# A change to a kernel

A Trainium2 kernel in Tile for eight cores. Each change is traced through the code before it is run; then its result is given, and at the end why.

## The inputs

From the reference program:

~~~python
kernel_name = 'mk_decoder_postln_d1_seqx_r4_56c701'
~~~

The reference program's inputs, by name, type and shape, before any split over the cores:

~~~text
x: bfloat16 [1, 2048, 256]
ctx_1024: bfloat16 [1, 1601, 256]
L0_attn_Wq: bfloat16 [64, 256]
L0_attn_Wk: bfloat16 [64, 256]
L0_attn_Wv: bfloat16 [64, 256]
L0_attn_Wo: bfloat16 [256, 64]
L0_xattn_Wq: bfloat16 [256, 1024]
L0_xattn_Wkv: bfloat16 [256, 2048]
L0_xattn_Wout: bfloat16 [1024, 256]
L0_xattn_bout: bfloat16 [256]
L0_ffn_w1_w: bfloat16 [1024, 256]
L0_ffn_w1_s: bfloat16 [1024]
L0_ffn_w2_w: bfloat16 [1024, 256]
L0_ffn_w2_s: bfloat16 [1024]
L0_ffn_h1_w: bfloat16 [1024, 1024]
L0_ffn_h1_s: bfloat16 [1024]
L0_ffn_h2_w: bfloat16 [1024, 1024]
L0_ffn_h2_s: bfloat16 [1024]
L0_ffn_w3_w: bfloat16 [256, 1024]
L0_ffn_w3_s: bfloat16 [256]
~~~

## The kernel

This version passes the check below.

~~~python
import numpy as np
import concourse.bass as bass
import concourse.tile as tile
from concourse import mybir
from concourse.expressions import smin
BF = mybir.dt.bfloat16
F32 = mybir.dt.float32
AF = mybir.ActivationFunctionType
OP = mybir.AluOpType
ET = mybir.EngineType
AX = ("core_a", "core_b", "hbm")
NCTX = 1601
D = 256
H = 1024
ROWS = 256
EXW = 72
def input_shard_spec():
    return {"x": (None, AX, None), "L0_xattn_Wkv": (AX, None)}
def _table():
    t = np.zeros((8, 16), np.float32)
    for r in range(8):
        t[r, 0:8] = np.arange(8) < r
        t[r, 8] = -float(256 * r - min(256 * r, NCTX - 256))
        t[r, 9] = float(NCTX - 256 * r)
    return t
def kernel(tc, ins, outs):
    nc = tc.nc
    out = outs[0]
    x, ctx = ins["x"], ins["ctx_1024"]
    wq, wk, wv, wo = (ins["L0_attn_W" + c] for c in "qkvo")
    xwkv, xwout, xbout = ins["L0_xattn_Wkv"], ins["L0_xattn_Wout"], ins["L0_xattn_bout"]
    w1, w2, h1, h2, w3 = (ins["L0_ffn_%s_w" % n] for n in ("w1", "w2", "h1", "h2", "w3"))
    s1, s2, sh1, sh2, s3 = (ins["L0_ffn_%s_s" % n] for n in ("w1", "w2", "h1", "h2", "w3"))
    table = nc.inline_tensor(_table(), name="rank_table")
    with (
        tc.sbuf_pool(name="sb", bufs=1) as sb,
        tc.psum_pool(name="ps", bufs=1) as pp,
        tc.manual_schedule(engines={ET.PE, ET.Activation, ET.DVE, ET.Pool, ET.SP}),
    ):
        def bank(i, name, dt=F32):
            return pp.tile([128, 512 if dt == F32 else 1024], dt, name=name, tag="b%d" % i, bufs=1)
        def T(shape, dt, name, **kw):
            return sb.tile(shape, dt, name=name, **kw)
        def transpose(dst, src, n=128):
            nc.tensor.transpose(dst, src, ident[:, 0:n])
        dif = T([128, 2, ROWS], F32, "dif")
        nc.gpsimd.iota(dif[:], pattern=[[-128, 2], [1, ROWS]], base=0, channel_multiplier=-1,
                       allow_small_or_imprecise_dtypes=True)
        xo = T([128, 2, D], BF, "xo")
        nc.sync.dma_start(out=xo[:], in_=x[0].rearrange("(j p) d -> p j d", p=128))
        wn = T([128, 3, D], BF, "wn")
        for i, w in enumerate((wk, wv, wq)):
            nc.sync.dma_start(out=wn[0:64, i, :], in_=w[:, :])
        xwv = T([128, H], BF, "xwv")
        nc.sync.dma_start(out=xwv[0:32, :], in_=xwkv[:, H : 2 * H])
        xwo = T([128, 8, D], BF, "xwo")
        nc.sync.dma_start(out=xwo[:], in_=xwout[:, :].rearrange("(b p) d -> p b d", p=128))
        won = T([128, 2, 128], BF, "won")
        nc.sync.dma_start(out=won[:, :, 0:64], in_=wo[:, :].rearrange("(j p) k -> p j k", p=128))
        bo = T([128, D], BF, "bo")
        nc.gpsimd.memset(bo[:], 0.0)
        nc.sync.dma_start(out=bo[0:1, :], in_=xbout[None, :])
        scn = T([128, 128], BF, "scn")
        nc.gpsimd.memset(scn[:], 0.0)
        for i, s in enumerate((s1, s2, sh1, sh2)):
            nc.sync.dma_start(out=scn[8 * i : 8 * i + 8, :], in_=s.rearrange("(b p) -> b p", p=128))
        s3b = T([128, D], BF, "s3b")
        nc.sync.dma_start(out=s3b[:], in_=s3[None, :].to_broadcast([128, D]))
        zt = T([128, 512], BF, "zt")
        nc.vector.memset(zt[:], 0.0)
        eps = T([128, 1], F32, "eps")
        nc.vector.memset(eps[:], 1e-5)
        junk = T([128, 1], F32, "junk")
        nc.scalar.activation(junk[:], eps[:], AF.Exp)
        pid = nc.scalar.partition_id()
        tab = T([128, 16], F32, "tab")
        nc.scalar.dma_start(out=tab[:], in_=table[bass.ds(pid, 1), :].to_broadcast([128, 16]))
        ctxa = T([128, 2, D], BF, "ctxa")
        nc.scalar.dma_start(out=ctxa[:], in_=ctx[0, bass.ds(smin(pid * 256, NCTX - 256), 256), :].rearrange(
            "(j p) d -> p j d", p=128))
        nc.vector.memset(wn[64:128], 0.0)
        ident = T([128, 128], BF, "ident")
        nc.vector.tensor_scalar(ident[:], dif[:, 0, 0:128], 0.0, None, op0=OP.is_equal)
        kf = T([128, 2, 128], BF, "kf")
        nc.vector.memset(kf[:, :, 64:128], 0.0)
        vo = T([128, 2, 65], BF, "vo")
        nc.vector.memset(vo[:, :, 64:65], 1.0)
        nc.vector.memset(xwv[32:64, :], 0.0)
        nc.gpsimd.memset(xwv[64:128, :], 0.0)
        imask = T([128, 8, 128], BF, "imask")
        nc.vector.memset(imask[:], 0.0)
        c128 = T([128, 128], BF, "c128")
        nc.vector.memset(c128[:], 1.0 / 128)
        ones = T([128, 256], BF, "ones")
        nc.vector.memset(ones[:], 1.0)
        nc.vector.memset(won[:, :, 64:128], 0.0)
        xwvT = T([128, 384], BF, "xwvT")
        nc.vector.memset(xwvT[:, 256:384], 0.0)
        woT = T([65, D + 1], BF, "woT")
        nc.vector.memset(woT[:], 0.0)
        nc.vector.memset(woT[64:65, D : D + 1], 1.0)
        cmask = T([128, 384], BF, "cmask")
        ex = T([128, 8, EXW], BF, "ex")
        M = T([128, 2, D], BF, "M")
        every = [T([128, 8, D], BF, "every%d" % j) for j in range(2)]
        pw = bank(7, "pw")
        def warm(n, cols=128):
            for _ in range(n):
                nc.tensor.matmul(pw[:, 0:cols], zt[:, 0:128], zt[:, 0:cols], start=True, stop=True)
        with tc.collective(
            replica_groups=[list(range(8))], shared_outs=[ex[:], M[:]], sems=2
        ) as cc:
            warm(4, 512)
            xoT = T([128, 2, ROWS], BF, "xoT")
            wT = T([128, 3, 2, 64], BF, "wT")
            px_ = [bank(k, "px_%d" % k, BF) for k in range(2)]
            for k in range(2):
                for j in range(2):
                    transpose(px_[k][:, j * 128 : j * 128 + 128], xo[:, j, k * 128 : k * 128 + 128])
            pwT = [bank(2 + i, "pwT%d" % i, BF) for i in range(3)]
            for i in range(2):
                for k in range(2):
                    transpose(pwT[i][:, k * 64 : k * 64 + 64], wn[:, i, k * 128 : k * 128 + 128], 64)
            nc.vector.tensor_copy(xoT[:, 0, :], px_[0][:, 0:256])
            nc.scalar.copy(wT[:, 0].rearrange("p k c -> p (k c)"), pwT[0][:, 0:128])
            nc.scalar.copy(xoT[:, 1, :], px_[1][:, 0:256])
            nc.vector.tensor_copy(wT[:, 1].rearrange("p k c -> p (k c)"), pwT[1][:, 0:128])
            for k in range(2):
                transpose(pwT[2][:, k * 64 : k * 64 + 64], wn[:, 2, k * 128 : k * 128 + 128], 64)
            warm(2)
            pk, pv = bank(5, "pk"), bank(6, "pv")
            for j in range(2):
                o = pk[:, j * 64 : j * 64 + 64]
                nc.tensor.matmul(o, c128[:], ones[:, 0:64], start=True, stop=False)
                for k in range(2):
                    nc.tensor.matmul(o, xoT[:, k, j * 128 : j * 128 + 128], wT[:, 0, k, :],
                                     start=False, stop=(k == 1))
            for j in range(2):
                for k in range(2):
                    nc.tensor.matmul(pv[:, j * 64 : j * 64 + 64], xoT[:, k, j * 128 : j * 128 + 128],
                                     wT[:, 1, k, :], start=(k == 0), stop=(k == 1))
            negone = T([128, 1], F32, "negone")
            nc.gpsimd.memset(negone[:], -1.0)
            ke = T([128, 128], F32, "ke")
            nc.scalar.activation(ke[:], pk[:, 0:128], AF.Exp, bias=negone[:])
            nc.scalar.copy(wT[:, 2].rearrange("p k c -> p (k c)"), pwT[2][:, 0:128])
            rm = T([128, 2], BF, "rm")
            nc.vector.tensor_copy(vo[:, :, 0:64], pv[:, 0:128].rearrange("p (j c) -> p j c", j=2))
            nc.vector.tensor_scalar(rm[:], dif[:, :, 0], tab[:, 8:9], None, op0=OP.is_le)
            nc.vector.scalar_tensor_tensor(kf[:, :, 0:64], ke[:].rearrange("p (j c) -> p j c", j=2), 1.0,
                                           pk[:, 0:128].rearrange("p (j c) -> p j c", j=2),
                                           op0=OP.min, op1=OP.max)
            pq = bank(0, "pq")
            for k in range(2):
                nc.tensor.matmul(pq[0:64, 0:256], wT[:, 2, k, :], xoT[:, k, :], start=(k == 0), stop=False)
            nc.tensor.matmul(pq[0:64, 0:256], c128[:, 0:64], ones[:], start=False, stop=True)
            cperm = ctxa[:].rearrange("p j (c b) -> p j b c", b=2)
            psum_c = bank(1, "psum_c")
            for b in range(2):
                for j in range(2):
                    nc.tensor.matmul(psum_c[:, b : b + 1], cperm[:, j, b], rm[:, j : j + 1],
                                     start=(j == 0), stop=(j == 1))
            pS = bank(2, "pS")
            for j in range(2):
                nc.tensor.matmul(pS[:, 0:65], kf[:, j, :], vo[:, j, :], start=(j == 0), stop=(j == 1))
            pay = T([128, EXW], BF, "pay")
            nc.vector.memset(pay[:], 0.0)
            nc.vector.tensor_copy(pay[:, 66:68], psum_c[:, 0:2])
            nc.vector.tensor_copy(pay[:, 0:65], pS[:, 0:65])
            nc.gpsimd.tensor_tensor(imask[:, :, 0:64], ident[:, 0:64].unsqueeze(1).to_broadcast([128, 8, 64]),
                                    tab[:, 0:8].unsqueeze(2).to_broadcast([128, 8, 64]), op=OP.mult)
            cc.remote_dma_broadcast_einops(ex[:], pay[:], remote_sem=cc.sems[0], repeat="R p f -> S p R f")
            cc.wait_inc(cc.sems[0], 16, acquire=[ex[:]])
            pxw = bank(3, "pxw", BF)
            for ib in range(8):
                transpose(pxw[:, ib * 32 : ib * 32 + 32], xwv[:, ib * 128 : ib * 128 + 128], 32)
            nc.scalar.copy(xwvT[:, 0:256], pxw[:, 0:256])
            qT = T([128, ROWS], BF, "qT")
            nc.gpsimd.memset(qT[:], 0.0)
            qe = T([64, 256], F32, "qe")
            nc.scalar.activation(qe[:], pq[0:64, 0:256], AF.Exp, bias=negone[0:64])
            nc.scalar.activation(junk[:], eps[:], AF.Sqrt)
            pkT = bank(4, "pkT", BF)
            for j in range(2):
                transpose(pkT[:, j * 128 : j * 128 + 128], kf[:, j, :])
            kT = T([128, ROWS], BF, "kT")
            nc.vector.tensor_copy(kT[:], pkT[:, 0:256])
            nc.vector.scalar_tensor_tensor(qT[0:64, :], qe[:], 1.0, pq[0:64, 0:256], op0=OP.min, op1=OP.max)
            nc.vector.tensor_scalar(cmask[:, 0:256], dif[:, 0, 0:256], 0.0, None, op0=OP.is_ge)
            nc.vector.tensor_scalar(cmask[:, 256:384], dif[:, 0, 0:128], 0.0, None, op0=OP.is_ge)
            pw_ = bank(6, "pw_", BF)
            for j in range(2):
                transpose(pw_[:, j * 128 : j * 128 + 128], won[:, j, :])
            pa = bank(5, "pa")
            nc.tensor.matmul(pa[:, 0:256], kT[:, 0:128], qT[:], start=True, stop=True)
            nc.tensor.matmul(pa[:, 256:384], kT[:, 128:256], qT[:, 128:256], start=True, stop=True)
            aT = T([128, 384], BF, "aT")
            nc.vector.tensor_tensor(aT[:], pa[:, 0:384], cmask[:], op=OP.mult)
            nc.vector.tensor_copy(woT[0:64, 0:D], pw_[0:64, 0:D])
            sel = T([128, 2, ROWS], BF, "sel")
            nc.gpsimd.tensor_scalar(sel[:], dif[:], tab[:, 8:9], None, op0=OP.is_equal)
            pM = bank(3, "pM")
            for ib in range(8):
                nc.tensor.matmul(pM[:, 0:256], xwvT[:, ib * 32 : ib * 32 + 128], xwo[:, ib, :],
                                 start=(ib == 0), stop=(ib == 7))
            mine = T([32, D], BF, "mine")
            nc.scalar.copy(mine[:], pM[0:32, 0:256])
            cc.remote_dma_broadcast_einops(M[:], mine[:], remote_sem=cc.sems[1],
                                           repeat="R (q b) d -> S (R q) b d", sizes={"b": 2})
            cc.wait_inc(cc.sems[1], 16, acquire=[M[:]])
        w1T = T([128, 2, H], BF, "w1T")
        w2T = T([128, 2, H], BF, "w2T")
        h1T = T([128, 8, H], BF, "h1T")
        h2T = T([128, 8, H], BF, "h2T")
        w3T = T([128, 8, D], BF, "w3T")
        for c in range(2):
            sl = slice(c * 512, (c + 1) * 512)
            for w, wT_ in ((w1, w1T), (w2, w2T)):
                nc.sync.dma_start_transpose(out=wT_[:, :, sl], in_=w[sl, :])
        for w, wT_ in ((h1, h1T), (h2, h2T)):
            for c in range(2):
                sl = slice(c * 512, (c + 1) * 512)
                nc.sync.dma_start_transpose(out=wT_[:, :, sl], in_=w[sl, :])
        nc.sync.dma_start_transpose(out=w3T[:], in_=w3[:, :])
        pc = bank(2, "pc")
        for b in range(2):
            for j in range(2):
                nc.tensor.matmul(pc[:, b * 256 : b * 256 + 256], cperm[:, j, b], sel[:, j, :],
                                 start=(j == 0), stop=(j == 1))
        csel = T([128, 2, ROWS], F32, "csel")
        nc.scalar.copy(csel[:], pc[:, 0:512].rearrange("p (b s) -> p b s", b=2))
        thr = T([128, 1], F32, "thr")
        nc.gpsimd.tensor_tensor(thr[:], tab[:, 9:10], dif[:, 0, 0:1], op=OP.add)
        mmean = T([128, ROWS], F32, "mmean")
        nc.gpsimd.tensor_scalar(mmean[:], dif[:, 0, :], thr[:], 1.0 / NCTX, op0=OP.is_ge, op1=OP.mult)
        pP = bank(4, "pP")
        for r in range(8):
            nc.tensor.matmul(pP[:, 0:65], imask[:, r, :], ex[:, r, 0:65], start=(r == 0), stop=(r == 7))
        S = T([128, 65], BF, "S")
        nc.vector.tensor_copy(S[:], pP[:, 0:65])
        meanT = T([128, 2], F32, "meanT")
        nc.vector.tensor_reduce(meanT[:], ex[:, :, 66:68].rearrange("p r c -> p c r"),
                                axis=mybir.AxisListType.X, op=OP.add)
        ctxT = T([128, 2, ROWS], BF, "ctxT")
        cm = T([128, 2, ROWS], F32, "cm")
        for b in range(2):
            nc.gpsimd.tensor_scalar(cm[:, b, :], mmean[:], meanT[:, b : b + 1], None, op0=OP.mult)
        nc.gpsimd.tensor_tensor(ctxT[:], cm[:], csel[:], op=OP.add)
        pn = bank(0, "pn")
        nc.tensor.matmul(pn[0:65, 0:256], vo[:, 0, :], aT[:, 0:256], start=True, stop=False)
        nc.tensor.matmul(pn[0:65, 128:256], vo[:, 1, :], aT[:, 256:384], start=False, stop=False)
        nc.tensor.matmul(pn[0:65, 0:256], S[:], qT[:], start=False, stop=True)
        nT = T([65, 256], BF, "nT")
        po = [bank(5 + j, "po%d" % j) for j in range(2)]
        for j in range(2):
            js = slice(j * 128, j * 128 + 128)
            nc.scalar.copy(nT[:, js], pn[0:65, js])
            nc.tensor.matmul(po[j][:, 0 : D + 1], nT[:, js], woT[:], start=True, stop=True)
        psc = bank(4, "psc", BF)
        transpose(psc[:, 0:32], scn[:], 32)
        sc = T([128, 32], F32, "sc")
        px = [bank(3, "px0"), bank(1, "px1")]
        for j in range(2):
            nc.tensor.matmul(px[j][:, 0:256], ones[:, 0:128], bo[:], start=True, stop=False)
            for b in range(2):
                nc.tensor.matmul(px[j][:, 0:256], ctxT[:, b, j * 128 : j * 128 + 128], M[:, b, :],
                                 start=False, stop=(b == 1))
        x1 = [T([128, D], F32, "x1_%d" % j) for j in range(2)]
        z = [T([128, D], BF, "z%d" % j) for j in range(2)]
        x2 = T([128, 2, D], BF, "x2")
        x2T = T([128, 2, ROWS], BF, "x2T")
        den, e1, rs = ([T([128, 1], F32, "%s%d" % (n, j)) for j in range(2)] for n in ("den", "e1", "rs"))
        mv = {}
        def stats(src, tag, bias, r):
            st = T([128, 6], F32, tag + "st")
            mv[tag] = T([128, 2], F32, tag + "mv")
            nc.vector.bn_stats(st[:], src)
            nc.vector.bn_aggr(mv[tag][:], st[:])
            nc.scalar.activation(r[:], mv[tag][:, 1:2], AF.Sqrt, bias=bias)
        def a1(j):
            nc.vector.tensor_scalar(den[j][:], po[j][:, D : D + 1], 1e-6, None, op0=OP.add)
            nc.vector.scalar_tensor_tensor(x1[j][:], xo[:, j, :], den[j][:], po[j][:, 0:D], op0=OP.mult, op1=OP.add)
            nc.vector.scalar_tensor_tensor(e1[j][:], den[j][:], 1e-5, den[j][:], op0=OP.mult, op1=OP.mult)
            stats(x1[j][:], "a%d" % j, e1[j][:], rs[j])
        def a2(j):
            nc.vector.reciprocal(rs[j][:], rs[j][:])
            nc.vector.scalar_tensor_tensor(z[j][:], x1[j][:], rs[j][:], px[j][:, 0:256], op0=OP.mult, op1=OP.add)
            stats(z[j][:], "b%d" % j, eps[:], rs[j])
        def a3(j):
            nc.vector.reciprocal(rs[j][:], rs[j][:])
            nc.vector.tensor_scalar(x2[:, j, :], z[j][:], mv["b%d" % j][:, 0:1], rs[j][:],
                                    op0=OP.subtract, op1=OP.mult)
            js = slice(j * 128, j * 128 + 128)
            pt = [bank((0, 5)[j] + k * 2, "pt%d%d" % (j, k), BF) for k in range(2)]
            for k in range(2):
                transpose(pt[k][:, 0:128], x2[:, j, k * 128 : k * 128 + 128])
            nc.scalar.copy(x2T[:, 0, js], pt[0][:, 0:128])
            nc.vector.tensor_copy(x2T[:, 1, js], pt[1][:, 0:128])
        a1(0)
        a1(1)
        nc.vector.tensor_copy(sc[:], psc[:, 0:32])
        warm(6, 512)
        a2(0)
        a2(1)
        a3(0)
        rot = [3]
        def nb():
            rot[0] = (rot[0] + 1) % 7
            return rot[0]
        ha = T([128, 8, ROWS], BF, "ha")
        hb = T([128, 8, ROWS], BF, "hb")
        hc = T([128, 8, ROWS], BF, "hc")
        def glu(hf):
            s = slice(hf * 128, hf * 128 + 128)
            for o in range(8):
                pg = bank(nb(), "pg")
                for i, wT in enumerate((w1T, w2T)):
                    for k in range(2):
                        nc.tensor.matmul(pg[:, i * 128 : i * 128 + 128], wT[:, k, o * 128 : o * 128 + 128],
                                         x2T[:, k, s], start=(k == 0), stop=(k == 1))
                sg = T([128, 128], F32, "sg", tag="sg", bufs=3)
                nc.scalar.activation(sg[:], pg[:, 0:128], AF.Silu, scale=sc[:, o : o + 1])
                nc.vector.scalar_tensor_tensor(ha[:, o, s], pg[:, 128:256], sc[:, 8 + o : 9 + o], sg[:],
                                               op0=OP.mult, op1=OP.mult)
        def hidden(wT, src, dst, so, s):
            n = s.stop - s.start
            for o in range(8):
                ph = bank(nb(), "ph")
                for k in range(8):
                    nc.tensor.matmul(ph[:, 0:n], wT[:, k, o * 128 : o * 128 + 128], src[:, k, s],
                                     start=(k == 0), stop=(k == 7))
                nc.scalar.activation(dst[:, o, s], ph[:, 0:n], AF.Gelu, scale=sc[:, so + o : so + o + 1])
        def last(cc, j):
            py = bank(nb(), "py")
            for k in range(8):
                nc.tensor.matmul(py[:, 0:256], hc[:, k, j * 128 : j * 128 + 128], w3T[:, k, :],
                                 start=(k == 0), stop=(k == 7))
            x3 = T([128, D], F32, "x3", tag="x3", bufs=2)
            r3 = T([128, 1], F32, "r3%d" % j)
            nc.vector.tensor_tensor(x3[:], py[:, 0:256], x2[:, j, :], op=OP.add)
            stats(x3[:], "c%d" % j, eps[:], r3)
            nc.vector.reciprocal(r3[:], r3[:])
            y = T([128, D], BF, "y%d" % j)
            nc.vector.tensor_scalar(y[:], x3[:], mv["c%d" % j][:, 0:1], r3[:], op0=OP.subtract, op1=OP.mult)
            cc.remote_dma_broadcast_einops(every[j][:], y[:], remote_sem=cc.sems[j],
                                           repeat="R p f -> S p R f")
            cc.wait_inc(cc.sems[j], 16, acquire=[every[j][:]])
            nc.sync.dma_start(out=out[0].rearrange("(r j p) d -> j p r d", r=8, p=128)[j], in_=every[j][:])
        glu(0)
        a3(1)
        glu(1)
        hidden(h1T, ha, hb, 16, slice(0, 256))
        nc.vector.tensor_tensor(w3T[:], w3T[:], s3b[:].unsqueeze(1).to_broadcast([128, 8, D]), op=OP.mult)
        with tc.collective(
            replica_groups=[list(range(8))], shared_outs=[every[0][:], every[1][:]], sems=2
        ) as cc:
            hidden(h2T, hb, hc, 24, slice(0, 128))
            last(cc, 0)
            hidden(h2T, hb, hc, 24, slice(128, 256))
            last(cc, 1)
~~~

## The check

Each version is built for the chip and then run in the instruction-level simulator with its race detector on. The run must end, and the outputs must be finite and agree with the reference within bounds. A version can fail by a data race, a semaphore race, a deadlock, NaN or inf, wrong values, a read of memory that it has not written, or a refusal by the build. The simulator fills memory that was never written with NaN and refuses most reads of bytes that still belong to an earlier tile. Tile gives a tile its slot at its first write; tiles of one tag take their slots in the order in which the code first writes them, while other ready work may be reordered; a deadlock over slots is found when the kernel is built.

## Change 1, to the kernel above

~~~diff
--- before.py
+++ after.py
@@ -13,7 +13,6 @@
 D = 256
 H = 1024
 ROWS = 256
-EXW = 72
 def input_shard_spec():
     return {"x": (None, AX, None), "L0_xattn_Wkv": (AX, None)}
 def _table():
@@ -54,14 +53,16 @@
         xwv = T([128, H], BF, "xwv")
         nc.sync.dma_start(out=xwv[0:32, :], in_=xwkv[:, H : 2 * H])
         xwo = T([128, 8, D], BF, "xwo")
-        nc.sync.dma_start(out=xwo[:], in_=xwout[:, :].rearrange("(b p) d -> p b d", p=128))
+        for q in range(4):
+            nc.gpsimd.dma_start(out=xwo[:, 2 * q : 2 * q + 2, :],
+                                in_=xwout[q * 256 : q * 256 + 256, :].rearrange("(b p) d -> p b d", p=128))
         won = T([128, 2, 128], BF, "won")
         nc.sync.dma_start(out=won[:, :, 0:64], in_=wo[:, :].rearrange("(j p) k -> p j k", p=128))
         bo = T([128, D], BF, "bo")
-        nc.gpsimd.memset(bo[:], 0.0)
+        nc.vector.memset(bo[:], 0.0)
         nc.sync.dma_start(out=bo[0:1, :], in_=xbout[None, :])
         scn = T([128, 128], BF, "scn")
-        nc.gpsimd.memset(scn[:], 0.0)
+        nc.vector.memset(scn[:], 0.0)
         for i, s in enumerate((s1, s2, sh1, sh2)):
             nc.sync.dma_start(out=scn[8 * i : 8 * i + 8, :], in_=s.rearrange("(b p) -> b p", p=128))
         s3b = T([128, D], BF, "s3b")
@@ -85,22 +86,23 @@
         nc.vector.memset(kf[:, :, 64:128], 0.0)
         vo = T([128, 2, 65], BF, "vo")
         nc.vector.memset(vo[:, :, 64:65], 1.0)
-        nc.vector.memset(xwv[32:64, :], 0.0)
-        nc.gpsimd.memset(xwv[64:128, :], 0.0)
-        imask = T([128, 8, 128], BF, "imask")
-        nc.vector.memset(imask[:], 0.0)
         c128 = T([128, 128], BF, "c128")
         nc.vector.memset(c128[:], 1.0 / 128)
-        ones = T([128, 256], BF, "ones")
+        ones = T([128, 128], BF, "ones")
         nc.vector.memset(ones[:], 1.0)
+        nc.vector.memset(xwv[32:64, :], 0.0)
         nc.vector.memset(won[:, :, 64:128], 0.0)
         xwvT = T([128, 384], BF, "xwvT")
         nc.vector.memset(xwvT[:, 256:384], 0.0)
+        qT = T([128, ROWS], BF, "qT")
+        nc.vector.memset(qT[64:128, :], 0.0)
+        ex = T([128, 8, 65], BF, "ex")
+        nc.vector.memset(ex[64:128, :, :], 0.0)
+        nc.gpsimd.memset(xwv[64:128, :], 0.0)
+        imask = T([128, 8, 128], BF, "imask")
         woT = T([65, D + 1], BF, "woT")
-        nc.vector.memset(woT[:], 0.0)
-        nc.vector.memset(woT[64:65, D : D + 1], 1.0)
-        cmask = T([128, 384], BF, "cmask")
-        ex = T([128, 8, EXW], BF, "ex")
+        tri = T([128, 128], BF, "tri")
+        exc = T([128, 8, 2], BF, "exc")
         M = T([128, 2, D], BF, "M")
         every = [T([128, 8, D], BF, "every%d" % j) for j in range(2)]
         pw = bank(7, "pw")
@@ -108,7 +110,7 @@
             for _ in range(n):
                 nc.tensor.matmul(pw[:, 0:cols], zt[:, 0:128], zt[:, 0:cols], start=True, stop=True)
         with tc.collective(
-            replica_groups=[list(range(8))], shared_outs=[ex[:], M[:]], sems=2
+            replica_groups=[list(range(8))], shared_outs=[ex[:], exc[:], M[:]], sems=3
         ) as cc:
             warm(4, 512)
             xoT = T([128, 2, ROWS], BF, "xoT")
@@ -125,9 +127,7 @@
             nc.scalar.copy(wT[:, 0].rearrange("p k c -> p (k c)"), pwT[0][:, 0:128])
             nc.scalar.copy(xoT[:, 1, :], px_[1][:, 0:256])
             nc.vector.tensor_copy(wT[:, 1].rearrange("p k c -> p (k c)"), pwT[1][:, 0:128])
-            for k in range(2):
-                transpose(pwT[2][:, k * 64 : k * 64 + 64], wn[:, 2, k * 128 : k * 128 + 128], 64)
-            warm(2)
+            warm(3)
             pk, pv = bank(5, "pk"), bank(6, "pv")
             for j in range(2):
                 o = pk[:, j * 64 : j * 64 + 64]
@@ -139,75 +139,82 @@
                 for k in range(2):
                     nc.tensor.matmul(pv[:, j * 64 : j * 64 + 64], xoT[:, k, j * 128 : j * 128 + 128],
                                      wT[:, 1, k, :], start=(k == 0), stop=(k == 1))
-            negone = T([128, 1], F32, "negone")
-            nc.gpsimd.memset(negone[:], -1.0)
+            for k in range(2):
+                transpose(pwT[2][:, k * 64 : k * 64 + 64], wn[:, 2, k * 128 : k * 128 + 128], 64)
             ke = T([128, 128], F32, "ke")
-            nc.scalar.activation(ke[:], pk[:, 0:128], AF.Exp, bias=negone[:])
+            nc.scalar.activation(ke[:], pk[:, 0:128], AF.Exp, bias=-1.0)
             nc.scalar.copy(wT[:, 2].rearrange("p k c -> p (k c)"), pwT[2][:, 0:128])
-            rm = T([128, 2], BF, "rm")
+            nc.vector.memset(imask[:], 0.0)
             nc.vector.tensor_copy(vo[:, :, 0:64], pv[:, 0:128].rearrange("p (j c) -> p j c", j=2))
-            nc.vector.tensor_scalar(rm[:], dif[:, :, 0], tab[:, 8:9], None, op0=OP.is_le)
             nc.vector.scalar_tensor_tensor(kf[:, :, 0:64], ke[:].rearrange("p (j c) -> p j c", j=2), 1.0,
                                            pk[:, 0:128].rearrange("p (j c) -> p j c", j=2),
                                            op0=OP.min, op1=OP.max)
-            pq = bank(0, "pq")
-            for k in range(2):
-                nc.tensor.matmul(pq[0:64, 0:256], wT[:, 2, k, :], xoT[:, k, :], start=(k == 0), stop=False)
-            nc.tensor.matmul(pq[0:64, 0:256], c128[:, 0:64], ones[:], start=False, stop=True)
+            warm(2)
+            pq = [bank(j, "pq%d" % j) for j in range(2)]
+            for j in range(2):
+                o = pq[j][0:64, 0:128]
+                nc.tensor.matmul(o, c128[:, 0:64], ones[:], start=True, stop=False)
+                for k in range(2):
+                    nc.tensor.matmul(o, wT[:, 2, k, :], xoT[:, k, j * 128 : j * 128 + 128],
+                                     start=False, stop=(k == 1))
+            pS = bank(2, "pS")
+            for j in range(2):
+                nc.tensor.matmul(pS[:, 0:65], kf[:, j, :], vo[:, j, :], start=(j == 0), stop=(j == 1))
+            pay = T([64, 65], BF, "pay")
+            nc.vector.tensor_copy(pay[:], pS[0:64, 0:65])
+            nc.gpsimd.tensor_tensor(imask[:, :, 0:64], ident[:, 0:64].unsqueeze(1).to_broadcast([128, 8, 64]),
+                                    tab[:, 0:8].unsqueeze(2).to_broadcast([128, 8, 64]), op=OP.mult)
+            cc.remote_dma_broadcast_einops(ex[0:64], pay[:], remote_sem=cc.sems[0], repeat="R p f -> S p R f")
+            cc.wait_inc(cc.sems[0], 16, acquire=[ex[:]])
+            qe = [T([64, 128], F32, "qe%d" % j) for j in range(2)]
+            for j in range(2):
+                nc.scalar.activation(qe[j][:], pq[j][0:64, 0:128], AF.Exp, bias=-1.0)
+            pkT = bank(4, "pkT", BF)
+            for j in range(2):
+                transpose(pkT[:, j * 128 : j * 128 + 128], kf[:, j, :])
+            kT = T([128, ROWS], BF, "kT")
+            nc.scalar.copy(kT[:], pkT[:, 0:256])
+            nc.scalar.activation(junk[:], eps[:], AF.Sqrt)
+            for j in range(2):
+                nc.vector.scalar_tensor_tensor(qT[0:64, j * 128 : j * 128 + 128], qe[j][:], 1.0,
+                                               pq[j][0:64, 0:128], op0=OP.min, op1=OP.max)
+            rm = T([128, 2], BF, "rm")
+            nc.vector.tensor_scalar(rm[:], dif[:, :, 0], tab[:, 8:9], None, op0=OP.is_le)
+            nc.vector.tensor_scalar(tri[:], dif[:, 0, 0:128], 0.0, None, op0=OP.is_ge)
+            pxw = bank(3, "pxw", BF)
+            for ib in range(8):
+                transpose(pxw[:, ib * 32 : ib * 32 + 32], xwv[:, ib * 128 : ib * 128 + 128], 32)
+            nc.vector.tensor_copy(xwvT[:, 0:256], pxw[:, 0:256])
             cperm = ctxa[:].rearrange("p j (c b) -> p j b c", b=2)
-            psum_c = bank(1, "psum_c")
+            psum_c = bank(6, "psum_c")
             for b in range(2):
                 for j in range(2):
                     nc.tensor.matmul(psum_c[:, b : b + 1], cperm[:, j, b], rm[:, j : j + 1],
                                      start=(j == 0), stop=(j == 1))
-            pS = bank(2, "pS")
-            for j in range(2):
-                nc.tensor.matmul(pS[:, 0:65], kf[:, j, :], vo[:, j, :], start=(j == 0), stop=(j == 1))
-            pay = T([128, EXW], BF, "pay")
-            nc.vector.memset(pay[:], 0.0)
-            nc.vector.tensor_copy(pay[:, 66:68], psum_c[:, 0:2])
-            nc.vector.tensor_copy(pay[:, 0:65], pS[:, 0:65])
-            nc.gpsimd.tensor_tensor(imask[:, :, 0:64], ident[:, 0:64].unsqueeze(1).to_broadcast([128, 8, 64]),
-                                    tab[:, 0:8].unsqueeze(2).to_broadcast([128, 8, 64]), op=OP.mult)
-            cc.remote_dma_broadcast_einops(ex[:], pay[:], remote_sem=cc.sems[0], repeat="R p f -> S p R f")
-            cc.wait_inc(cc.sems[0], 16, acquire=[ex[:]])
-            pxw = bank(3, "pxw", BF)
-            for ib in range(8):
-                transpose(pxw[:, ib * 32 : ib * 32 + 32], xwv[:, ib * 128 : ib * 128 + 128], 32)
-            nc.scalar.copy(xwvT[:, 0:256], pxw[:, 0:256])
-            qT = T([128, ROWS], BF, "qT")
-            nc.gpsimd.memset(qT[:], 0.0)
-            qe = T([64, 256], F32, "qe")
-            nc.scalar.activation(qe[:], pq[0:64, 0:256], AF.Exp, bias=negone[0:64])
-            nc.scalar.activation(junk[:], eps[:], AF.Sqrt)
-            pkT = bank(4, "pkT", BF)
-            for j in range(2):
-                transpose(pkT[:, j * 128 : j * 128 + 128], kf[:, j, :])
-            kT = T([128, ROWS], BF, "kT")
-            nc.vector.tensor_copy(kT[:], pkT[:, 0:256])
-            nc.vector.scalar_tensor_tensor(qT[0:64, :], qe[:], 1.0, pq[0:64, 0:256], op0=OP.min, op1=OP.max)
-            nc.vector.tensor_scalar(cmask[:, 0:256], dif[:, 0, 0:256], 0.0, None, op0=OP.is_ge)
-            nc.vector.tensor_scalar(cmask[:, 256:384], dif[:, 0, 0:128], 0.0, None, op0=OP.is_ge)
-            pw_ = bank(6, "pw_", BF)
-            for j in range(2):
-                transpose(pw_[:, j * 128 : j * 128 + 128], won[:, j, :])
-            pa = bank(5, "pa")
-            nc.tensor.matmul(pa[:, 0:256], kT[:, 0:128], qT[:], start=True, stop=True)
-            nc.tensor.matmul(pa[:, 256:384], kT[:, 128:256], qT[:, 128:256], start=True, stop=True)
-            aT = T([128, 384], BF, "aT")
-            nc.vector.tensor_tensor(aT[:], pa[:, 0:384], cmask[:], op=OP.mult)
-            nc.vector.tensor_copy(woT[0:64, 0:D], pw_[0:64, 0:D])
-            sel = T([128, 2, ROWS], BF, "sel")
-            nc.gpsimd.tensor_scalar(sel[:], dif[:], tab[:, 8:9], None, op0=OP.is_equal)
-            pM = bank(3, "pM")
+            payc = T([128, 2], BF, "payc")
+            nc.vector.tensor_copy(payc[:], psum_c[:, 0:2])
+            cc.remote_dma_broadcast_einops(exc[:], payc[:], remote_sem=cc.sems[1], repeat="R p f -> S p R f")
+            cc.wait_inc(cc.sems[1], 16, acquire=[exc[:]])
+            pa0, pa1 = bank(5, "pa0"), bank(0, "pa1")
+            aT = T([128, 3, 128], BF, "aT")
+            nc.tensor.matmul(pa0[:, 0:128], kT[:, 0:128], qT[:, 0:128], start=True, stop=True)
+            nc.vector.tensor_tensor(aT[:, 0, :], pa0[:, 0:128], tri[:], op=OP.mult)
+            nc.tensor.matmul(pa1[:, 0:128], kT[:, 0:128], qT[:, 128:256], start=True, stop=True)
+            nc.tensor.matmul(pa1[:, 128:256], kT[:, 128:256], qT[:, 128:256], start=True, stop=True)
+            pM = bank(1, "pM")
             for ib in range(8):
                 nc.tensor.matmul(pM[:, 0:256], xwvT[:, ib * 32 : ib * 32 + 128], xwo[:, ib, :],
                                  start=(ib == 0), stop=(ib == 7))
+            pP = bank(4, "pP")
+            for r in range(8):
+                nc.tensor.matmul(pP[:, 0:65], imask[:, r, :], ex[:, r, :], start=(r == 0), stop=(r == 7))
+            S = T([128, 65], BF, "S")
+            nc.vector.tensor_copy(S[:], pP[:, 0:65])
             mine = T([32, D], BF, "mine")
             nc.scalar.copy(mine[:], pM[0:32, 0:256])
-            cc.remote_dma_broadcast_einops(M[:], mine[:], remote_sem=cc.sems[1],
+            cc.remote_dma_broadcast_einops(M[:], mine[:], remote_sem=cc.sems[2],
                                            repeat="R (q b) d -> S (R q) b d", sizes={"b": 2})
-            cc.wait_inc(cc.sems[1], 16, acquire=[M[:]])
+            cc.wait_inc(cc.sems[2], 16, acquire=[M[:]])
         w1T = T([128, 2, H], BF, "w1T")
         w2T = T([128, 2, H], BF, "w2T")
         h1T = T([128, 8, H], BF, "h1T")
@@ -222,87 +229,110 @@
                 sl = slice(c * 512, (c + 1) * 512)
                 nc.sync.dma_start_transpose(out=wT_[:, :, sl], in_=w[sl, :])
         nc.sync.dma_start_transpose(out=w3T[:], in_=w3[:, :])
-        pc = bank(2, "pc")
+        nc.vector.tensor_copy(aT[:, 1, :], pa1[:, 0:128])
+        nc.vector.tensor_tensor(aT[:, 2, :], pa1[:, 128:256], tri[:], op=OP.mult)
+        pwo = bank(5, "pwo", BF)
+        for j in range(2):
+            transpose(pwo[:, j * 128 : j * 128 + 128], won[:, j, :])
+        nc.vector.memset(woT[:], 0.0)
+        nc.vector.memset(woT[64:65, D : D + 1], 1.0)
+        nc.vector.tensor_copy(woT[0:64, 0:D], pwo[0:64, 0:D])
+        pn = [bank((2, 3)[j], "pn%d" % j) for j in range(2)]
+        nc.tensor.matmul(pn[0][0:65, 0:128], vo[:, 0, :], aT[:, 0, :], start=True, stop=False)
+        nc.tensor.matmul(pn[0][0:65, 0:128], S[:], qT[:, 0:128], start=False, stop=True)
+        nc.tensor.matmul(pn[1][0:65, 0:128], S[:], qT[:, 128:256], start=True, stop=False)
+        for t in range(2):
+            nc.tensor.matmul(pn[1][0:65, 0:128], vo[:, t, :], aT[:, 1 + t, :], start=False, stop=(t == 1))
+        nT = [T([65, 128], BF, "nT%d" % j) for j in range(2)]
+        po = [bank((6, 0)[j], "po%d" % j) for j in range(2)]
+        for j in range(2):
+            nc.scalar.copy(nT[j][:], pn[j][0:65, 0:128])
+            nc.tensor.matmul(po[j][:, 0 : D + 1], nT[j][:], woT[:], start=True, stop=True)
+        sel = T([128, 2, ROWS], BF, "sel")
+        nc.vector.tensor_scalar(sel[:], dif[:], tab[:, 8:9], None, op0=OP.is_equal)
+        pc = bank(4, "pc")
         for b in range(2):
             for j in range(2):
                 nc.tensor.matmul(pc[:, b * 256 : b * 256 + 256], cperm[:, j, b], sel[:, j, :],
                                  start=(j == 0), stop=(j == 1))
-        csel = T([128, 2, ROWS], F32, "csel")
-        nc.scalar.copy(csel[:], pc[:, 0:512].rearrange("p (b s) -> p b s", b=2))
+        ctxT = T([128, 2, 2, ROWS], BF, "ctxT")
+        nc.scalar.copy(ctxT[:, 0], pc[:, 0:512].rearrange("p (b s) -> p b s", b=2))
         thr = T([128, 1], F32, "thr")
         nc.gpsimd.tensor_tensor(thr[:], tab[:, 9:10], dif[:, 0, 0:1], op=OP.add)
-        mmean = T([128, ROWS], F32, "mmean")
-        nc.gpsimd.tensor_scalar(mmean[:], dif[:, 0, :], thr[:], 1.0 / NCTX, op0=OP.is_ge, op1=OP.mult)
-        pP = bank(4, "pP")
-        for r in range(8):
-            nc.tensor.matmul(pP[:, 0:65], imask[:, r, :], ex[:, r, 0:65], start=(r == 0), stop=(r == 7))
-        S = T([128, 65], BF, "S")
-        nc.vector.tensor_copy(S[:], pP[:, 0:65])
+        late = T([128, ROWS], BF, "late")
+        nc.gpsimd.tensor_scalar(late[:], dif[:, 0, :], thr[:], None, op0=OP.is_ge)
         meanT = T([128, 2], F32, "meanT")
-        nc.vector.tensor_reduce(meanT[:], ex[:, :, 66:68].rearrange("p r c -> p c r"),
-                                axis=mybir.AxisListType.X, op=OP.add)
-        ctxT = T([128, 2, ROWS], BF, "ctxT")
-        cm = T([128, 2, ROWS], F32, "cm")
-        for b in range(2):
-            nc.gpsimd.tensor_scalar(cm[:, b, :], mmean[:], meanT[:, b : b + 1], None, op0=OP.mult)
-        nc.gpsimd.tensor_tensor(ctxT[:], cm[:], csel[:], op=OP.add)
-        pn = bank(0, "pn")
-        nc.tensor.matmul(pn[0:65, 0:256], vo[:, 0, :], aT[:, 0:256], start=True, stop=False)
-        nc.tensor.matmul(pn[0:65, 128:256], vo[:, 1, :], aT[:, 256:384], start=False, stop=False)
-        nc.tensor.matmul(pn[0:65, 0:256], S[:], qT[:], start=False, stop=True)
-        nT = T([65, 256], BF, "nT")
-        po = [bank(5 + j, "po%d" % j) for j in range(2)]
-        for j in range(2):
-            js = slice(j * 128, j * 128 + 128)
-            nc.scalar.copy(nT[:, js], pn[0:65, js])
-            nc.tensor.matmul(po[j][:, 0 : D + 1], nT[:, js], woT[:], start=True, stop=True)
-        psc = bank(4, "psc", BF)
-        transpose(psc[:, 0:32], scn[:], 32)
-        sc = T([128, 32], F32, "sc")
-        px = [bank(3, "px0"), bank(1, "px1")]
-        for j in range(2):
-            nc.tensor.matmul(px[j][:, 0:256], ones[:, 0:128], bo[:], start=True, stop=False)
-            for b in range(2):
-                nc.tensor.matmul(px[j][:, 0:256], ctxT[:, b, j * 128 : j * 128 + 128], M[:, b, :],
-                                 start=False, stop=(b == 1))
+        nc.vector.tensor_reduce(meanT[:], exc[:].rearrange("p r c -> p c r"), axis=mybir.AxisListType.X, op=OP.add)
+        def mean_rows(b):
+            nc.vector.tensor_scalar(ctxT[:, 1, b, :], late[:], meanT[:, b : b + 1], 1.0 / NCTX,
+                                    op0=OP.mult, op1=OP.mult)
         x1 = [T([128, D], F32, "x1_%d" % j) for j in range(2)]
         z = [T([128, D], BF, "z%d" % j) for j in range(2)]
         x2 = T([128, 2, D], BF, "x2")
         x2T = T([128, 2, ROWS], BF, "x2T")
-        den, e1, rs = ([T([128, 1], F32, "%s%d" % (n, j)) for j in range(2)] for n in ("den", "e1", "rs"))
+        den, e1, rs, ve = ([T([128, 1], F32, "%s%d" % (n, j)) for j in range(2)] for n in ("den", "e1", "rs", "ve"))
+        mhalf = T([128, 1], F32, "mhalf")
+        nc.gpsimd.memset(mhalf[:], -0.5)
         mv = {}
-        def stats(src, tag, bias, r):
+        def bn(src, tag):
             st = T([128, 6], F32, tag + "st")
             mv[tag] = T([128, 2], F32, tag + "mv")
             nc.vector.bn_stats(st[:], src)
             nc.vector.bn_aggr(mv[tag][:], st[:])
-            nc.scalar.activation(r[:], mv[tag][:, 1:2], AF.Sqrt, bias=bias)
-        def a1(j):
+            return mv[tag][:, 1:2]
+        def rsqrt_pool(dst, tmp, var, add):
+            nc.vector.tensor_tensor(tmp[:], var, add, op=OP.add)
+            nc.gpsimd.tensor_tensor(dst[:], tmp[:], mhalf[:], op=OP.pow)
+        def den_(j):
             nc.vector.tensor_scalar(den[j][:], po[j][:, D : D + 1], 1e-6, None, op0=OP.add)
+        def x1_(j):
             nc.vector.scalar_tensor_tensor(x1[j][:], xo[:, j, :], den[j][:], po[j][:, 0:D], op0=OP.mult, op1=OP.add)
+        def e1_(j):
             nc.vector.scalar_tensor_tensor(e1[j][:], den[j][:], 1e-5, den[j][:], op0=OP.mult, op1=OP.mult)
-            stats(x1[j][:], "a%d" % j, e1[j][:], rs[j])
-        def a2(j):
-            nc.vector.reciprocal(rs[j][:], rs[j][:])
+        def z_(j):
             nc.vector.scalar_tensor_tensor(z[j][:], x1[j][:], rs[j][:], px[j][:, 0:256], op0=OP.mult, op1=OP.add)
-            stats(z[j][:], "b%d" % j, eps[:], rs[j])
-        def a3(j):
-            nc.vector.reciprocal(rs[j][:], rs[j][:])
+        def x2_(j):
             nc.vector.tensor_scalar(x2[:, j, :], z[j][:], mv["b%d" % j][:, 0:1], rs[j][:],
                                     op0=OP.subtract, op1=OP.mult)
+        def x2T_(j, b, act):
             js = slice(j * 128, j * 128 + 128)
-            pt = [bank((0, 5)[j] + k * 2, "pt%d%d" % (j, k), BF) for k in range(2)]
+            pt = [bank(b[k], "pt%d%d" % (j, k), BF) for k in range(2)]
             for k in range(2):
                 transpose(pt[k][:, 0:128], x2[:, j, k * 128 : k * 128 + 128])
-            nc.scalar.copy(x2T[:, 0, js], pt[0][:, 0:128])
+            (nc.scalar.copy if act else nc.vector.tensor_copy)(x2T[:, 0, js], pt[0][:, 0:128])
             nc.vector.tensor_copy(x2T[:, 1, js], pt[1][:, 0:128])
-        a1(0)
-        a1(1)
+        psc = bank(2, "psc", BF)
+        transpose(psc[:, 0:32], scn[:], 32)
+        sc = T([128, 32], F32, "sc")
+        px = [bank(5, "px0"), bank(1, "px1")]
+        for j in range(2):
+            nc.tensor.matmul(px[j][:, 0:256], ones[:], bo[:], start=True, stop=False)
+            for h in range(2):
+                for b in range(2):
+                    nc.tensor.matmul(px[j][:, 0:256], ctxT[:, h, b, j * 128 : j * 128 + 128], M[:, b, :],
+                                     start=False, stop=(h == 1 and b == 1))
+        warm(4, 512)
+        den_(0)
+        x1_(0)
+        e1_(0)
+        va = bn(x1[0][:], "a0")
+        nc.scalar.activation(rs[0][:], va, AF.Sqrt, bias=e1[0][:])
+        nc.scalar.activation(junk[:], eps[:], AF.Silu)
+        mean_rows(0)
+        mean_rows(1)
+        nc.vector.reciprocal(rs[0][:], rs[0][:])
+        den_(1)
+        z_(0)
+        x1_(1)
+        vb = bn(z[0][:], "b0")
+        rsqrt_pool(rs[0], ve[0], vb, eps[:])
+        e1_(1)
+        rsqrt_pool(rs[1], ve[1], bn(x1[1][:], "a1"), e1[1][:])
         nc.vector.tensor_copy(sc[:], psc[:, 0:32])
-        warm(6, 512)
-        a2(0)
-        a2(1)
-        a3(0)
+        x2_(0)
+        x2T_(0, (6, 2), True)
+        z_(1)
+        rsqrt_pool(rs[1], ve[1], bn(z[1][:], "b1"), eps[:])
         rot = [3]
         def nb():
             rot[0] = (rot[0] + 1) % 7
@@ -310,17 +340,17 @@
         ha = T([128, 8, ROWS], BF, "ha")
         hb = T([128, 8, ROWS], BF, "hb")
         hc = T([128, 8, ROWS], BF, "hc")
-        def glu(hf):
-            s = slice(hf * 128, hf * 128 + 128)
-            for o in range(8):
+        def glu(os, s):
+            n = s.stop - s.start
+            for o in os:
                 pg = bank(nb(), "pg")
-                for i, wT in enumerate((w1T, w2T)):
+                for i, wT_ in enumerate((w1T, w2T)):
                     for k in range(2):
-                        nc.tensor.matmul(pg[:, i * 128 : i * 128 + 128], wT[:, k, o * 128 : o * 128 + 128],
+                        nc.tensor.matmul(pg[:, i * n : i * n + n], wT_[:, k, o * 128 : o * 128 + 128],
                                          x2T[:, k, s], start=(k == 0), stop=(k == 1))
-                sg = T([128, 128], F32, "sg", tag="sg", bufs=3)
-                nc.scalar.activation(sg[:], pg[:, 0:128], AF.Silu, scale=sc[:, o : o + 1])
-                nc.vector.scalar_tensor_tensor(ha[:, o, s], pg[:, 128:256], sc[:, 8 + o : 9 + o], sg[:],
+                sg = T([128, 256], F32, "sg", tag="sg", bufs=3)
+                nc.scalar.activation(sg[:, 0:n], pg[:, 0:n], AF.Silu, scale=sc[:, o : o + 1])
+                nc.vector.scalar_tensor_tensor(ha[:, o, s], pg[:, n : 2 * n], sc[:, 8 + o : 9 + o], sg[:, 0:n],
                                                op0=OP.mult, op1=OP.mult)
         def hidden(wT, src, dst, so, s):
             n = s.stop - s.start
@@ -336,19 +366,21 @@
                 nc.tensor.matmul(py[:, 0:256], hc[:, k, j * 128 : j * 128 + 128], w3T[:, k, :],
                                  start=(k == 0), stop=(k == 7))
             x3 = T([128, D], F32, "x3", tag="x3", bufs=2)
-            r3 = T([128, 1], F32, "r3%d" % j)
+            r3, v3 = T([128, 1], F32, "r3%d" % j), T([128, 1], F32, "v3%d" % j)
             nc.vector.tensor_tensor(x3[:], py[:, 0:256], x2[:, j, :], op=OP.add)
-            stats(x3[:], "c%d" % j, eps[:], r3)
-            nc.vector.reciprocal(r3[:], r3[:])
+            rsqrt_pool(r3, v3, bn(x3[:], "c%d" % j), eps[:])
             y = T([128, D], BF, "y%d" % j)
             nc.vector.tensor_scalar(y[:], x3[:], mv["c%d" % j][:, 0:1], r3[:], op0=OP.subtract, op1=OP.mult)
             cc.remote_dma_broadcast_einops(every[j][:], y[:], remote_sem=cc.sems[j],
                                            repeat="R p f -> S p R f")
             cc.wait_inc(cc.sems[j], 16, acquire=[every[j][:]])
             nc.sync.dma_start(out=out[0].rearrange("(r j p) d -> j p r d", r=8, p=128)[j], in_=every[j][:])
-        glu(0)
-        a3(1)
-        glu(1)
+        half = [slice(0, 128), slice(128, 256)]
+        glu(range(4), half[0])
+        x2_(1)
+        x2T_(1, (4, 5), False)
+        glu(range(4, 8), slice(0, 256))
+        glu(range(4), half[1])
         hidden(h1T, ha, hb, 16, slice(0, 256))
         nc.vector.tensor_tensor(w3T[:], w3T[:], s3b[:].unsqueeze(1).to_broadcast([128, 8, D]), op=OP.mult)
         with tc.collective(
~~~

### Trace

1. The diff, hunk by hunk.
 - `EXW` is removed.
 - `xwo` is loaded by four `nc.gpsimd.dma_start` calls instead of one on sync. The `bo` and `scn` memsets move to vector.
 - `ones` shrinks to [128,128]. `qT` and `ex` (now [128,8,65]) get vector memsets of rows 64:128. `tri` and `exc` are new. The `woT` memsets move later.
 - The collective has three shared outputs and `sems=3`.
 - `pq` splits into banks 0 and 1, and `pay` becomes [64,65]. `payc`/`exc` use sems[1] and `M` uses sems[2]. `psum_c` is in bank 6, `pa0` and `pa1` in 5 and 0, `pM` in 1, `pP` in 4. `bias=-1.0` replaces `negone`.
 - After the collective: `pwo` is in bank 5, `pn` in 2 and 3, `po` in 6 and 0, `pc` in 4. `ctxT` becomes [128,2,2,ROWS], with `late` and `mean_rows`.
 - Norms: `rsqrt_pool` uses Pool `pow`. `px` is in 5 and 1, `psc` in 2, `pt` in (6,2) and (4,5).
 - `glu` takes an `os` range and a slice. `sg` is 256 wide.
 - `last` uses `rsqrt_pool`.

2. `xwo` load: q=0 writes `xwo[:, 0:2, :]` from rows 0:256, and q=3 writes `xwo[:, 6:8, :]` from rows 768:1024. All eight blocks are covered once, with block index b = row // 128 as before. Closed.

3. Does anything still use columns 128:256 of `ones`? The readers are `ones[:, 0:64]` in pk, `ones[:]` as moving operand for the 128 columns of `o` in pq, and `ones[:]` as stationary operand in px. All fit 128 columns.

4. First exchange. `pay[:]` is written whole, 64x65, from `pS[0:64, 0:65]`. It goes to `ex[0:64]`, pattern "R p f -> S p R f" with p=64, R=8, f=65. Rows 64:128 come from `nc.vector.memset(ex[64:128, :, :], 0.0)` before the collective opens, so every byte of `ex[:, r, :]` read by `pP` has a writer. The local memset and the remote writes touch disjoint partitions. `imask` columns 64:128 are zero from the memset, and columns 0:64 come from the Pool multiply traced after that memset. Closed by those lines.

5. Semaphores: sems[0] counts ex, sems[1] counts exc, sems[2] counts M, each with one `wait_inc(..., 16, ...)` and one broadcast. With `sems=3` the indices are 0 to 2. No counter is shared within the collective.

6. Are `qT` and `kT` fully defined? `qT[64:128, :]` has the memset. `qT[0:64]` gets j=0 columns 0:128 and j=1 columns 128:256. `kf` columns 64:128 are zero, so `pkT` rows 64:128 are zero. `kT` copies all 256 columns. Closed.

7. `aT` and `pn`. `aT[:,0]` is pa0 masked by tri, `aT[:,1]` is a plain copy of pa1 columns 0:128 (keys 0:128, queries 128:256, all causal), and `aT[:,2]` is masked. pn[0] takes vo0·aT0 + S·q. pn[1] takes S·q, then vo0·aT1 + vo1·aT2. The first matmul of each starts and the rest do not, and each has its own bank. `S` is written inside the collective. `woT` gets its memset, the corner of 1.0, then rows 0:64, in that traced order before `po` reads it. Values agree with the former form.

8. Bank succession through the first half. Bank 0: px_0, pq0, pa1, po1. Bank 1: px_1, pq1, pM, px1. Bank 2: pwT0, pS, pn0, psc, pt01. Bank 3: pwT1, pxw, pn1. Bank 4: pwT2, pkT, pP, pc. Bank 5: pk, pa0, pwo, px0. Bank 6: pv, psum_c, po0, pt00. In each case the last reader of the earlier tile is written above the first write of the next; for example `z_(0)` reads px0 before glu reaches bank 5, and `x1_(1)` reads po1 before glu reaches bank 0. No slot cycle appears.

9. glu rotation from rot=3. The first four pieces take 4, 5, 6, 0. Then pt1 takes 4 and 5. `glu(range(4, 8), slice(0, 256))` takes 1, 2, 3, 4, and the last four take 5, 6, 0, 1. At n=256 pg uses columns 0:512, exactly one 2 KiB bank. The second group's start clears bits and not data, and the first group is already complete, as the Trainium skill's PSUM page describes. ha[0:4] gets both halves, and ha[4:8] gets all 256 columns. Closed.

10. New operands. A ScalarE bias may be an immediate according to the Trainium skill's ScalarE page. Pool `pow` takes only SBUF tiles `ve`, `v3`, `mhalf`, so the no-PSUM rule is met. Whether the builder accepts `pow` there, the Trainium skill does not say. `mhalf` is written by a Pool memset before its first use.

11. Who writes `ctxT`, and when? The tile holds four planes, (h, b).
 - Plane h=0: `nc.scalar.copy(ctxT[:, 0], pc[:, 0:512]...)`, columns 0:512 into both b. Written before use.
 - Plane h=1: the only writer is `nc.vector.tensor_scalar(ctxT[:, 1, b, :], late[:], ...)`, inside `def mean_rows(b)`. A definition emits nothing; the instruction appears where the function is called.

12. The calls are `mean_rows(0)` and `mean_rows(1)`, placed after `nc.scalar.activation(junk[:], eps[:], AF.Silu)`. The readers are in the px loop, above `warm(4, 512)`:
 `nc.tensor.matmul(px[j][:, 0:256], ctxT[:, h, b, j * 128 : j * 128 + 128], M[:, b, :], ...)`.
 For j=0: the bias, (h,b)=(0,0), (0,1), then (1,0), which reads `ctxT[:, 1, 0, 0:128]`. At that point no traced instruction has written plane 1. The last trip, j=1, (1,1), reads `ctxT[:, 1, 1, 128:256]`, also unwritten.

13. Could the later write be ordered ahead of the read? Dependencies follow the order in which the code issues accesses: the matmul comes first and the write second, so this is a write-after-read, and `mean_rows` is held until those matmuls have read. PE has its own queue, but the edge between the two points the wrong way. The tile already has its slot from the scalar copy, so the read proceeds and does not block. No deadlock arises, and the pair is ordered, so it is not a race either.

14. What do the bytes contain? `ctxT` is the only tile of its name in a pool with bufs=1, so no earlier contents of its own name stand there, and no memset touches plane 1. The bytes are never written before the matmul reads them. If the read itself is not stopped, fill NaN would then pass into px[0] and px[1], `z_`, and every later row on each core.

15. `last`: r3 and v3 have separate names per j, `bn` writes mv before the add reads its variance column, and sems[j] is used once each. Nothing there precedes the failure.

16. Weighing: the exchanges, banks and flags hold. The px matmuls with h=1 read half of `ctxT` before its only writer is issued, on every core and every schedule. The forecast is a read of never-written memory. NaN in the outputs is the consequence if the read itself is not stopped. A builder refusal of Pool `pow` is only possible, and no printed line shows it.

Verdict before the run: it reads memory that it has not written, or goes out of bounds (chance of passing: 3 in 100).

### Result

The version read memory that it had not written, or went out of bounds.

~~~text
concourse.bass_interp.WorkerFailure: Worker process crashed during simulation: 1 (exit code 1), 2 (exit code 1), 3 (exit code 1), 4 (exit code 1), 5 (exit code 1), 6 (exit code 1), 7 (exit code 1), 8 (exit code 1)
Worker 1 raised RuntimeError: Attempt to read data for sbuf tensor ctxT_346 (id: 55) accessed memory that's uninitialized
(The other workers' errors are in this exception's `raised`, and on stderr.)
~~~

## Trying a fix

Steps 11 to 13 found this fault: `ctxT_346` in the message is `ctxT`, whose plane 1 the px matmuls read before `mean_rows(0)` and `mean_rows(1)` are called. The workers named are 1 to 8. Both calls have to stand above the px loop.

~~~diff
--- before.py
+++ after.py
@@ -305,4 +305,6 @@
         transpose(psc[:, 0:32], scn[:], 32)
         sc = T([128, 32], F32, "sc")
+        mean_rows(0)
+        mean_rows(1)
         px = [bank(5, "px0"), bank(1, "px1")]
         for j in range(2):
@@ -319,6 +321,4 @@
         nc.scalar.activation(rs[0][:], va, AF.Sqrt, bias=e1[0][:])
         nc.scalar.activation(junk[:], eps[:], AF.Silu)
-        mean_rows(0)
-        mean_rows(1)
         nc.vector.reciprocal(rs[0][:], rs[0][:])
         den_(1)
~~~

Both calls now write all 256 columns of `ctxT[:, 1, 0]` and `ctxT[:, 1, 1]` before the loop reads them. Their inputs `late` and `meanT` are written above, so no queue cycle arises, and no tile grows. What the first stop may have hidden lies later: the values of Pool `pow`, the rewrites of `rs`, and the `glu` banks. Recounted, these hold, so a pass is likely. Chance of passing: 88 in 100.

The patched version passed the check.

The run confirms that the patched version passes the whole check, with Pool `pow`, the `rs` rewrites and the `glu` banks in it; it was not run on a chip. The patch cures the fault by order in the code: the px matmuls now wait for the mean rows that they read. It gives up one placement: `mean_rows` no longer stands between the `AF.Sqrt` activation and `nc.vector.reciprocal(rs[0][:], rs[0][:])`, but ahead of `den_(0)`.

## Why change 1 failed

The rule that decides the case comes from the code's order: Tile makes a read wait for a write only if the write is traced above it, and a function body is traced where it is called.

Before the change the same order protected the px matmuls. `nc.gpsimd.tensor_tensor(ctxT[:], cm[:], csel[:], op=OP.add)` wrote the whole tile above their loop, with no helper between.

On a chip the same order makes PE add products of leftover SBUF bytes in place of the mean rows, in both px banks. That is not run.

The trace in hindsight. The forecast was right, for the right cause. Steps 11 to 14 decided it, and they hold: the single writer of plane 1 in a function body, the calls below the reader, and the write-after-read edge.

Step 10 left open whether the builder accepts Pool `pow`. The failing version reached simulation, so the build accepts it. The patched version keeps each call of `rsqrt_pool` and passes, so its values are within the bounds too.

To carry over. When a change moves the writer of a tile, or of a part of it, into a helper function, find where the helper is called and compare that place with the first read of those bytes, since the definition emits nothing.
